# A change to a kernel

A Trainium2 kernel in raw Bass. Each change is traced through the code before it is run; then its result is given, and at the end why.

## The inputs

From the reference program:

~~~python
kernel_name = 'mk_seq_preln_d1_jaxref_r8_38cda3'
_drawn_inputs = setup_inputs
def setup_inputs(seed: int=0):
    np.random.seed(seed)
    _w = jnp.asarray
    def _L0_attn_setup():
        import jax, jax.numpy as jnp
        import numpy as np
        HEADS, D_MODEL, D_V = (16, 128, 64)
        D_K = D_MODEL // HEADS
        key = jax.random.key(seed)
        k1, k2, k3, k4, k5 = jax.random.split(key, 5)
        B, T = (2, 256)
        s = 1.0 / np.sqrt(D_MODEL)
        return {'x': jax.random.normal(k1, (B, T, D_MODEL), dtype=jnp.float32), 'Wq': jax.random.normal(k2, (D_MODEL, HEADS * D_K), dtype=jnp.float32) * s, 'Wk': jax.random.normal(k3, (D_MODEL, HEADS * D_K), dtype=jnp.float32) * s, 'Wv': jax.random.normal(k4, (D_MODEL, HEADS * D_V), dtype=jnp.float32) * s, 'Wo': jax.random.normal(k5, (HEADS * D_V, D_MODEL), dtype=jnp.float32) * (1.0 / np.sqrt(HEADS * D_V))}
    _L0_attn_in = _L0_attn_setup()
    def _L0_ffn_setup():
        import jax, jax.numpy as jnp
        import numpy as np
        NUM_EXPERTS = 8
        EXPERT_CAPACITY = 2.0
        key = jax.random.key(seed)
        k1, k2, k3, k4 = jax.random.split(key, 4)
        B, T, C, H, E = (4, 512, 128, 512, NUM_EXPERTS)
        x = jax.random.normal(k1, (B, T, C), jnp.float32)
        gate_w = jax.random.normal(k2, (C, E), jnp.float32) * 0.02
        w1 = jax.random.normal(k3, (E, C, H), jnp.float32) * 0.02
        w2 = jax.random.normal(k4, (E, H, C), jnp.float32) * 0.02
        return {'x': x, 'gate_w': gate_w, 'w1': w1, 'w2': w2}
    _L0_ffn_in = _L0_ffn_setup()
    _d = {'L0_attn_x': _L0_attn_in['x'], 'L0_attn_Wq': _L0_attn_in['Wq'], 'L0_attn_Wk': _L0_attn_in['Wk'], 'L0_attn_Wv': _L0_attn_in['Wv'], 'L0_attn_Wo': _L0_attn_in['Wo'], 'L0_ffn_gate_w': _L0_ffn_in['gate_w'], 'L0_ffn_w1': _L0_ffn_in['w1'], 'L0_ffn_w2': _L0_ffn_in['w2']}
    _x0 = _d['L0_attn_x']
    _d['L0_attn_x'] = jax.random.normal(jax.random.fold_in(jax.random.key(seed), 1), (16, 256, 128), dtype=_x0.dtype)
    del _x0
    return _d
def setup_inputs(seed=0):
    import zlib
    import numpy as np
    out = dict(_drawn_inputs(seed))
    spreads = {}
    factors = {'L0_ffn_gate_w': 5.358, 'L0_ffn_w1': 4.79, 'L0_ffn_w2': 4.711}
    for name, (base, spread) in spreads.items():
        noise = np.random.default_rng([zlib.crc32(name.encode()), seed]).standard_normal(out[name].shape)
        drawn = base * np.exp(spread * noise) if base else spread * noise
        out[name] = jnp.asarray(drawn.astype(out[name].dtype))
    for name, factor in factors.items():
        out[name] = (out[name] * factor).astype(out[name].dtype)
    return out
~~~

## The kernel

This version passes the check below. Parts that the changes do not touch are left out, as marked.

~~~python
import numpy as np
import concourse.bass as bass
from concourse import mybir
from contextlib import ExitStack
F32 = mybir.dt.float32
F32R = mybir.dt.float32r
BF16 = mybir.dt.bfloat16
U32 = mybir.dt.uint32
ALU = mybir.AluOpType
ACT = mybir.ActivationFunctionType
AX = mybir.AxisListType
P = 128
B, T, D = 16, 256, 128
TB = T // P
H, DK, DV = 16, 8, 64
HG = 4
G = H // HG
ROWS = P // HG
HALF = P // 2
UNITS = B * G
E, FF = 8, 512
CAP = 2 * T // E
HC = FF // P
EPS = 1e-5
MASKED = -1e30
RING = 2
EP = E // 2
QB = 4
LB = 2
LOADS = B // LB
LAST = B - QB
PASS = B // 2
STATIC = 10
SPLIT_UNITS = (60, 61, 62)
W1_UNITS = (59, 60, 61, 62)
TOP_UNITS = {**{u: (u - 45,) for u in range(45, 56)}, **{u: tuple(range(11 + 3 * (u - 56), 14 + 3 * (u - 56))) for u in range(56, 60)}}
GATHERED_AT = {1: (5,), 2: (6,), 3: (7,), 6: (8, 9), 7: (10, 11), 8: (12,), 9: (13,), 10: (14,), 11: (15,)}
def has(index, n):
    return not isinstance(index, int) or 0 <= index < n
def await_count(engine, sem, count):
    if not isinstance(count, int) or count > 0:
        engine.wait_ge(sem, count)
def bcast(ap, axis, n):
    ap = ap.unsqueeze(axis)
    shape = list(ap.shape)
    shape[axis] = n
    return ap.broadcast_to(shape)
def f32(ap):
    return ap.bitcast(F32)
def block_kernel(nc, x, w_q, w_k, w_v, w_o, gate_w, w1, w2, out):
    x_tiles = x.rearrange("b (t p) d -> p (b t) d", p=P)
    out_tiles = out.rearrange("b (t p) d -> p (b t) d", p=P)
    with ExitStack() as ctx:
        def sb(name, shape, dt=F32, scope=ctx):
            return scope.enter_context(nc.sbuf_tensor(name, shape, dt))
        def ps(name, shape):
            return ctx.enter_context(nc.psum_tensor(name, shape, F32))
        def sem(name):
            return ctx.enter_context(nc.semaphore(name))
        x_all = sb("x_all", [P, B * TB, D])
        xg_hi = sb("xg_hi", [P, B * TB, D], F32R)
        xg_lo = sb("xg_lo", [P, B * TB, D], F32R)
        gate_logit = sb("gate_logit", [P, B * TB, E])
        ident = sb("ident", [P, P])
        gate_sb = sb("gate_sb", [P, E])
        neg_half = sb("neg_half", [P, TB])
        eps_sb = sb("eps_sb", [P, TB])
        holds_wait = sb("holds_wait", [P, 1])
        holds_gelu = sb("holds_gelu", [P, 1])
        bn6 = sb("bn6", [P, TB, 6])
        mv1 = sb("mv1", [P, TB, 2])
        var1 = sb("var1", [P, TB])
        rstd1 = sb("rstd1", [P, TB])
        bn6b = sb("bn6b", [P, TB, 6])
        mv2 = sb("mv2", [P, TB, 2])
        var2 = sb("var2", [P, TB])
        rstd2 = sb("rstd2", [P, TB])
        neg_max = sb("neg_max", [P, RING, 2, HG])
        sums = sb("sums", [P, RING, 2, HG])
        inv = sb("inv", [P, RING, 2, HG])
        neg_top = sb("neg_top", [P, PASS * TB])
        shifted = sb("shifted", [P, PASS * TB, E])
        total = sb("total", [P, PASS * TB])
        inv_total = sb("inv_total", [P, PASS * TB])
        probs = sb("probs", [P, TB, PASS, E])
        left = sb("left", [HALF, T])
        top8 = sb("top8", [HALF, CAP // 8, 8])
        top_at = sb("top_at", [HALF, CAP // 8, 8], U32)
        tok_row = sb("tok_row", [HALF, CAP], BF16)
        tok_twice = sb("tok_twice", [HALF, 2, CAP])
        prob_twice = sb("prob_twice", [HALF, 2, CAP])
        slot_tok = sb("slot_tok", [P, EP, B])
        slot_prob = sb("slot_prob", [P, EP, B])
        tok_no = sb("tok_no", [P, TB])
        col_no = sb("col_no", [P, T], BF16)
        w2_first = sb("w2_first", [P, EP, HC, D])
        with nc.sbuf_tensor("w1_raw", [P, E, FF], F32) as w1_raw:
            pass
        w1_lo = sb("w1_lo", [P, E, FF], F32R)
        with ExitStack() as early:
            def sa(name, shape, dt=F32):
                return sb(name, shape, dt, early)
            k_diag_even = sa("k_diag_even", [P, G, HG, T], F32R)
            k_diag = [k_diag_even, sa("k_diag_odd", [P, G, HG, T], F32R)]
            qT = [sa(f"qT{r}", [P, G, T], F32R) for r in range(RING)]
            prob = [sa(f"prob{r}", [P, HG * 3 * P]) for r in range(RING)]
            probn = [sa(f"probn{r}", [P, HG * 3 * P]) for r in range(RING)]
            probT = [sa(f"probT{r}", [P, HG * 3 * P]) for r in range(RING)]
            v_odd = sa("v_odd", [P, TB, H * DV])
            v_sb = [sa("v_even", [P, TB, H * DV]), v_odd]
            wv_hi = sa("wv_hi", [P, H * DV], F32R)
            wv_lo = sa("wv_lo", [P, H * DV], F32R)
            qk_hi = sa("qk_hi", [P, 2, T], F32R)
            qk_lo = sa("qk_lo", [P, 2, T], F32R)
            ctxT = [sa(f"ctxT{r}", [P, 2, T]) for r in range(RING)]
            xn2 = sa("xn2", [P, TB, D])
            xn2T = sa("xn2T", [P, T])
            ident_bf = sa("ident_bf", [P, P], BF16)
            causal = sa("causal", [P, P], BF16)
            half_rows = sa("half_rows", [P, 2, P], BF16)
            half_masks = sa("half_masks", [P, 2, HALF], BF16)
            causal_halves = sa("causal_halves", [P, 2, HALF], BF16)
            low_rows_of = sa("low_rows_of", [P, 2, P], BF16)
            wo_sb = sa("wo_sb", [P, H * DV // P, D])
            wv_raw = sa("wv_raw", [P, H * DV])
            xT_hi = [sa(f"xT_hi{r}", [P, T], F32R) for r in range(RING)]
            xT_lo = [sa(f"xT_lo{r}", [P, T], F32R) for r in range(RING)]
            wqk_raw = sa("wqk_raw", [P, 2, H * DK])
            wqk_hi = sa("wqk_hi", [P, 2, H * DK], F32R)
            wqk_lo = sa("wqk_lo", [P, 2, H * DK], F32R)
            xn1 = sa("xn1", [P, TB, D])
            early_end = nc.sbuf_base
# ... lines 133 to 143 left out
        q_rows = nc.dram_tensor("q_rows", [H, 4, DK, T], F32).ap()
        k_rows = nc.dram_tensor("k_rows", [H, 4, DK, T], F32).ap()
        tok_rows = nc.dram_tensor("tok_rows", [P, CAP], BF16).ap()
# ... lines 147 to 161 left out
        def w2_of(e):
            return w2_first[:, e, :, :] if e < EP else w2_rest[:, e - EP, :, :]
        def out_ps_of(b):
            return out_ps if b < LAST else last_out_ps[b - LAST]
        def place_of(b):
            return place[b % RING][:, :, :] if b < B - RING else last_place[b % RING]
        XPARTS = (0, 1, 4, 8, 12, 16)
# ... lines 169 to 253 left out
        QK_STORES = 16 * 8
        QK_LOADS = 16 * (1 + HG)
        Q_HI, Q_LO = (0, q_rows, (0, 1)), (0, q_rows, (2, 3))
        K_HI, K_LO = (1, k_rows, (0, 2)), (1, k_rows, (1, 3))
        def store_rows(engine, source, rows):
            w, to, copies = rows
            for copy in copies:
                engine.dma_start(to[:, copy, :, :], f32(source[:, w, :])).then_inc(qk_stored, 16)
        def batches(engine, batch):
            for b in range(-2, B):
                batch(b, b % 2)
        def at(u, units):
            return isinstance(u, int) and u in units
# ... lines 267 to 269 left out
            def load_x(i):
                part = slice(XPARTS[i] * TB, XPARTS[i + 1] * TB)
                sp.dma_start(x_all[:, part, :], x_tiles[:, part, :]).then_inc(x_loaded[i], 16)
            def load_rows(b, groups, loaded):
                sp.dma_start(f32(qT[b % RING][:, groups, :]),
                             q_rows.rearrange("(j i) r d t -> (i r d) j t", j=G)[:, groups, :]).then_inc(loaded, 16)
                for i in range(HG):
                    sp.dma_start(f32(k_diag[b % RING][i * ROWS:(i + 1) * ROWS, groups, i, :]),
                                 k_rows.rearrange("(j i) r d t -> i (r d) j t", j=G)[i][:, groups, :]).then_inc(loaded, 16)
# ... lines 279 to 313 left out
            def store_toks(p):
                part = slice(p * HALF, (p + 1) * HALF)
                sp.wait_ge(row_ready[p], 1)
                sp.dma_start(tok_rows[part, :], tok_row[:, :]).then_inc(row_stored, 16)
                sp.wait_ge(row_stored, 16 * (p + 1))
            def load_toks(i):
                await_count(sp, pick_ready, (i - 1) * LB)
                if i < RING:
                    sp.wait_ge(qk_done, B)
                    sp.wait_ge(xT_done, B)
                    sp.wait_ge(w_lo, 3)
                sp.dma_start(toks[i % RING][:, :, :],
                             bcast(rows[i * LB:(i + 1) * LB, :], 0, P)).then_inc(toks_loaded[i], 16)
# ... lines 327 to 382 left out
            def norm_scale(b):
                pool.wait_ge(stats2, b + 1)
                nc.gpsimd.tensor_tensor(var2[:, :], mv2[:, :, 1], eps_sb[:, :], ALU.add).then_inc(var2_done, 1)
                pool.wait_ge(var2_done, b + 1)
                nc.gpsimd.tensor_tensor(rstd2[:, :], var2[:, :], neg_half[:, :], ALU.pow).then_inc(rstd2_done, 1)
            def split_w1(e):
                pool.wait_ge(w1_hi_done, e // 2 + 1)
                nc.gpsimd.tensor_tensor(w1_lo[:, e, :], w1_raw[:, e, :], f32(w1_hi[:, e, :]),
                                        ALU.subtract).then_inc(w1_ready, 1)
# ... lines 392 to 435 left out
        def _(act):
# ... lines 437 to 442 left out
            def zero_keys(r):
                act.wait_ge(consts, 4)
                for j in range(G):
                    last = nc.scalar.activation(k_diag[r][:, j, :, :].rearrange("p i t -> p (i t)"),
                                                eps_sb[:, 0:1].broadcast_to([P, HG * T]), ACT.Copy, scale=0.0)
                last.then_inc(zeroed, 1)
            zero_keys(0)
            def exps(r, block_, scores, keys, first, done):
                for i in range(HG):
                    last = nc.scalar.activation(
                        prob[r][:, first + i * keys:first + (i + 1) * keys], scores[:, i, :], ACT.Exp,
                        bias=neg_max[:, r, block_, i:i + 1], accum_out=sums[:, r, block_, i:i + 1])
                last.then_inc(done, 1)
            def copy_turned(w, rm):
                act.wait_ge(t_done, w * 3 + 1)
                await_count(act, ctx_done, w - 1)
                nc.scalar.activation(probT[rm][:, 0:512], t_ps[rm][:, :], ACT.Copy).then_inc(t_act, 1)
            def copy_turned_late(w, rm):
                act.wait_ge(t_done, w * 3 + 2)
                nc.scalar.activation(probT[rm][:, 512:1024], t_ps[1 - rm][:, :], ACT.Copy).then_inc(t_act, 1)
            def copy_xg(b):
                act.wait_ge(xn2_ready, b + 1)
                nc.scalar.activation(xg_hi[:, bass.ds(b * TB, TB), :], xn2[:, :, :], ACT.Copy).then_inc(xg_hi_done, 1)
            def split_w1(ep):
                pair = slice(2 * ep, 2 * ep + 2)
                if ep == 0:
                    act.wait_ge(w1_loaded, 16)
                    act.wait_ge(s1_done, UNITS - G)
                    act.wait_ge(s0_done, UNITS - G)
                nc.scalar.activation(w1_hi[:, pair, :], w1_raw[:, pair, :], ACT.Copy).then_inc(w1_hi_done, 1)
            def weights(p):
                act.wait_ge(route[p], 2)
                nc.scalar.activation(shifted[:, :, :], shifted[:, :, :], ACT.Exp).then_inc(weight_done[p], 1)
            def copy_xin(b):
                act.wait_ge(pick_done, b + 1)
                if b == 0:
                    act.wait_ge(s1_done, UNITS)
                    act.wait_ge(s0_done, UNITS)
                await_count(act, h_done, (b // QB - 1) * 16)
                nc.scalar.activation(xin_hi[b // QB % RING][:, :, b % QB, :], pick_ps[b % RING],
                                     ACT.Copy).then_inc(xin_hi_ready, 1)
            def gelu(n, k):
                act.wait_ge(h_done, 4 * n + k + 1)
                nc.scalar.activation(hT[n % RING][:, k // 2, 2 * (k % 2):2 * (k % 2) + 2, :],
                                     h_ps[k % 2], ACT.Gelu).then_inc(h_ready, 1)
            def split_y(m):
                act.wait_ge(y_ready, m + 1)
                if m == 0:
                    act.wait_ge(ctx_done, UNITS)
                    act.wait_ge(t_done, 3 * UNITS)
                await_count(act, out_done, (m // QB - 1) * QB)
                nc.scalar.activation(y_parts[m // QB % RING][:, :, m % EP, 0, :], y_sb[m % RING][:, :, :],
                                     ACT.Copy).then_inc(y_hi_ready, 1)
            def batch(b, par):
                for j in range(G):
                    u = b * G + j
                    r1, r2, rm = (j + 1) % RING, j % RING, (j + 1) % RING
                    if has(u + 1, UNITS):
                        act.wait_ge(max0, u + 2)
                        await_count(act, normed, u * 2)
                        exps(r1, 0, s0_ps, P, 0, exp0)
                    if j == 2 and has(b + 2, B):
                        act.wait_ge(xT_done, b + 3)
                        nc.scalar.activation(xT_hi[par][:, :], misc_ps[0][:, 0:T], ACT.Copy).then_inc(xT_hi_done, 1)
                    if j == 3 and has(b + 2, B):
                        act.wait_ge(qk_done, b + 3)
                        await_count(act, qk_stored, QK_STORES * (b + 2))
                        nc.scalar.activation(qk_hi[:, :, :], misc_ps[0][:, :].rearrange("p (a t) -> p a t", a=2),
                                             ACT.Copy).then_inc(qk_hi_done, 1)
                        if isinstance(b, int) and b == -2:
                            act.wait_ge(qk_hi_done, 1)
                            store_rows(act, qk_hi, K_HI)
                            act.wait_ge(wv_loaded, 16)
                            nc.scalar.activation(wv_hi[:, :], wv_raw[:, :], ACT.Copy).then_inc(w_hi, 1)
                            act.wait_ge(qk_lo_done, 1)
                            store_rows(act, qk_lo, K_LO)
                            zero_keys(1)
                    if has(u - 1, UNITS):
                        copy_turned(u - 1, rm)
                    if at(u, (63,)):
                        copy_xin(0)
                    if has(u + 1, UNITS):
                        act.wait_ge(max1, u + 2)
                        exps(r1, 1, s1_ps, T, HG * P, exp1)
                    if has(u - 1, UNITS):
                        copy_turned_late(u - 1, rm)
                    if at(u, (63,)):
                        copy_xin(1)
                    if has(u + 2, UNITS):
                        w, q = u + 2, (j + 2) % G
                        vb = par if j < 2 else 1 - par
                        act.wait_ge(v_done, w + 1)
                        await_count(act, ctx_done, w - q - G)
                        nc.scalar.activation(v_sb[vb][:, q % 2, (q // 2) * 512:(q // 2 + 1) * 512],
                                             misc_ps[0][:, :], ACT.Copy).then_inc(v_ready, 1)
                    if j == 1 and has(b - 2, B):
                        copy_xg(b - 2)
                    if at(u, (41,)):
                        weights(0)
                    if at(u, W1_UNITS):
                        split_w1(u - W1_UNITS[0])
            batches(act, batch)
            copy_turned(63, 1)
            copy_xin(2)
            copy_turned_late(63, 1)
            copy_xin(3)
            nc.scalar.activation(holds_gelu[:, :], eps_sb[:, 0:1], ACT.Gelu)
            copy_xg(B - 2)
            for ep in range(len(W1_UNITS), EP):
                split_w1(ep)
            for n in range(B + 2):
                for b in GATHERED_AT.get(n, ()):
                    copy_xin(b)
                m = n - 2
                if n < B:
                    if n == 0:
                        act.wait_ge(v_done, UNITS)
                    if n == 1:
                        act.wait_ge(wo_done, UNITS)
                        act.wait_ge(qk_stored, QK_STORES * B)
                    await_count(act, y_done, n - 1)
                    for k in range(4):
                        if k == 2 and has(m, B):
                            split_y(m)
                        gelu(n, k)
                        if n == 0 and k == 3:
                            copy_xin(4)
                        if n == 1 and k == 3:
                            copy_xg(B - 1)
                        if n == 2 and k == 3:
                            weights(1)
                elif has(m, B):
                    split_y(m)
        @block.vector
        def _(dve):
            def norm_stats(src, bn, mv, bn_done, bn_count, stats_done):
                nc.vector.memset(holds_wait[:, :], 0.0)
                for tb in range(TB):
                    last = nc.vector.bn_stats(bn[:, tb, :], src(tb))
                last.then_inc(bn_done, 1)
                dve.wait_ge(bn_done, bn_count)
                nc.vector.memset(holds_wait[:, :], 0.0)
                for tb in range(TB):
                    last = nc.vector.bn_aggr(mv[:, tb, :], bn[:, tb, :])
                last.then_inc(stats_done, 1)
            def norm(dst, src, mv, rstd, done):
                for tb in range(TB):
                    last = nc.vector.tensor_scalar(dst[:, tb, :], src(tb), mv[:, tb, 0:1], rstd[:, tb:tb + 1],
                                                   ALU.subtract, ALU.mult)
                last.then_inc(done, 1)
            def split_qk_weights():
                dve.wait_ge(w_hi, 2)
                nc.vector.scalar_tensor_tensor(out=wqk_lo[:, 0, :], in0=wqk_raw[:, 0, :], scalar=DK ** -0.5,
                                               in1=f32(wqk_hi[:, 0, :]), op0=ALU.mult, op1=ALU.subtract).then_inc(w_lo, 1)
                nc.vector.tensor_tensor(wqk_lo[:, 1, :], wqk_raw[:, 1, :], f32(wqk_hi[:, 1, :]),
                                        ALU.subtract).then_inc(w_lo, 1)
            def add_x(b):
                tiles = bass.ds(b * TB, TB)
                dve.wait_ge(wo_done, (b + 1) * G)
                nc.vector.tensor_tensor(x_all[:, tiles, :], misc_ps[1][:, 0:T].rearrange("p (t d) -> p t d", t=TB),
                                        x_all[:, tiles, :], ALU.add).then_inc(x1_ready, 1)
            def norm2_stats(b):
                dve.wait_ge(x1_ready, b + 1)
                await_count(dve, rstd2_done, b)
                norm_stats(lambda tb: x_all[:, b * TB + tb, :], bn6b, mv2, bn2_done, b + 1, stats2)
            def norm2(b):
                dve.wait_ge(rstd2_done, b + 1)
                await_count(dve, x2T_done, b)
                await_count(dve, xg_lo_done, b)
                norm(xn2, lambda tb: x_all[:, b * TB + tb, :], mv2, rstd2, xn2_ready)
            def copy_gate(b, source):
                dve.wait_ge(gate_done, b + 1)
                nc.vector.tensor_copy(gate_logit[:, bass.ds(b * TB, TB), :],
                                      source[:, 0:TB * E].rearrange("p (t e) -> p t e", t=TB)).then_inc(gate_ready, 1)
            def copy_x2T(b, source):
                dve.wait_ge(x2T_done, b + 1)
                await_count(dve, gate_done, b)
                nc.vector.tensor_copy(xn2T[:, :], source[:, 0:T]).then_inc(x2T_ready, 1)
            def split_xg(b):
                dve.wait_ge(xg_hi_done, b + 1)
                tiles = bass.ds(b * TB, TB)
                nc.vector.tensor_tensor(xg_lo[:, tiles, :], xn2[:, :, :], f32(xg_hi[:, tiles, :]),
                                        ALU.subtract).then_inc(xg_lo_done, 1)
            def copy_context(w, r):
                dve.wait_ge(ctx_done, w + 1)
                await_count(dve, wo_done, w - 1)
                nc.vector.tensor_copy(ctxT[r][:, :, :], ctx_ps[:, :, :]).then_inc(ctx_ready, 1)
            def copy_turned(w, rm):
                dve.wait_ge(t_done, w * 3 + 3)
                await_count(dve, ctx_done, w - 1)
                nc.vector.tensor_copy(probT[rm][:, 1024:1536], t_ps[rm][:, :]).then_inc(t_dve, 1)
            def shift_logits(p):
                logits = gate_logit[:, p * PASS * TB:(p + 1) * PASS * TB, :]
                dve.wait_ge(gate_ready, (p + 1) * PASS)
                nc.vector.tensor_reduce(out=neg_top[:, :], in_=logits, axis=AX.X, op=ALU.max,
                                        negate=True).then_inc(route[p], 1)
                dve.wait_ge(route[p], 1)
                nc.vector.tensor_tensor(shifted[:, :, :], logits, bcast(neg_top[:, :], 2, E),
                                        ALU.add).then_inc(route[p], 1)
            def softmax(p):
                dve.wait_ge(weight_done[p], 1)
                nc.vector.tensor_reduce(out=total[:, :], in_=shifted[:, :, :], axis=AX.X, op=ALU.add).then_inc(route[p], 1)
                dve.wait_ge(route[p], 3)
                nc.vector.reciprocal(inv_total[:, :], total[:, :]).then_inc(route[p], 1)
                dve.wait_ge(route[p], 4)
                if p == 1:
                    dve.wait_ge(probsT_done[0], 1)
                for tb in range(TB):
                    last = nc.vector.tensor_tensor(
                        probs[:, tb, :, :], shifted[:, :, :].rearrange("p (b t) e -> p t b e", t=TB)[:, tb, :, :],
                        bcast(inv_total[:, :].rearrange("p (b t) -> p t b", t=TB)[:, tb, :], 2, E), ALU.mult)
                last.then_inc(route[p], 1)
            def copy_probs(p, source):
                dve.wait_ge(probsT_done[p], 1)
                nc.vector.tensor_copy(left[:, :], source).then_inc(rounds[p], 1)
            def top_round(p, s):
                k, part = s // 3, s % 3
                if part == 0:
                    dve.wait_ge(rounds[p], 2 * k + 1)
                    nc.vector.max(out=top8[:, k, :], in_=left[:, :]).then_inc(rounds[p], 1)
                if part == 1:
                    dve.wait_ge(rounds[p], 2 * k + 2)
                    nc.vector.max_index(top_at[:, k, :], top8[:, k, :], left[:, :]).then_inc(found[p], 1)
                if part == 2:
                    dve.wait_ge(found[p], k + 1)
                    nc.vector.match_replace(out=left[:, :], in_to_replace=top8[:, k, :], in_values=left[:, :],
                                            imm_value=-1.0).then_inc(rounds[p], 1)
            def tops(p):
                dve.wait_ge(found[p], CAP // 8)
                at_ = top_at[:, :, :].rearrange("p k s -> p (k s)")
                if p == 1:
                    dve.wait_ge(row_stored, 16)
                    dve.wait_ge(twiceT_done[0], 1)
                nc.vector.tensor_copy(tok_row[:, :], at_).then_inc(row_ready[p], 1)
                nc.vector.tensor_copy(tok_twice[:, :, :], bcast(at_, 1, 2)).then_inc(twice_ready[p], 1)
                nc.vector.tensor_copy(prob_twice[:, :, :],
                                      bcast(top8[:, :, :].rearrange("p k s -> p (k s)"), 1, 2)).then_inc(twice_ready[p], 1)
            def slots(p):
                dve.wait_ge(twiceT_done[p], 1)
                for to, at_ in ((slot_tok, T), (slot_prob, T + HALF)):
                    by_pair = side_ps[:, at_:at_ + HALF].rearrange("p (b ep h) -> p h ep b", b=PASS, h=2)
                    for half in range(2):
                        rows = slice(half * CAP, (half + 1) * CAP)
                        nc.vector.tensor_copy(to[rows, :, p * PASS:(p + 1) * PASS],
                                              by_pair[rows, half, :, :]).then_inc(slots_ready[p], 1)
            def picks(b):
                if b % LB == 0:
                    dve.wait_ge(toks_loaded[b // LB], 16)
                if b == 0:
                    dve.wait_ge(numbered, 2)
                    dve.wait_ge(v_done, UNITS)
                await_count(dve, pick_done, b - 1)
                for tb in range(TB):
                    last = nc.vector.tensor_scalar(pick[b % RING][:, tb, :], toks[b // LB % RING][:, b % LB, :],
                                                   tok_no[:, tb:tb + 1], None, ALU.is_equal)
                last.then_inc(pick_ready, 1)
            def split_xin(b):
                dve.wait_ge(xin_hi_ready, b + 1)
                if b == QB:
                    dve.wait_ge(normed, 2 * UNITS)
                await_count(dve, h_done, (b // QB - 1) * 16)
                nc.vector.tensor_tensor(xin_lo[b // QB % RING][:, :, b % QB, :], pick_ps[b % RING],
                                        f32(xin_hi[b // QB % RING][:, :, b % QB, :]), ALU.subtract).then_inc(xin_lo_ready, 1)
            def placing(b):
                dve.wait_ge(slots_ready[b // PASS], 4)
                if b == 0:
                    dve.wait_ge(gate_done, B)
                    dve.wait_ge(wo_done, UNITS)
                    dve.wait_ge(s1_done, UNITS)
                    dve.wait_ge(xg_hi_done, B)
                    dve.wait_ge(xg_lo_done, B)
                for ep in range(EP):
                    last = nc.vector.tensor_scalar(place_of(b)[:, ep, :], col_no[:, :],
                                                   slot_tok[:, ep, b:b + 1], None, ALU.is_equal)
                last.then_inc(place_ready, 1)
            def add_out(b):
                tiles = slice(b * TB, (b + 1) * TB)
                dve.wait_ge(out_done, b + 1)
                nc.vector.tensor_tensor(x_all[:, tiles, :], out_ps_of(b)[:, :, 0, :], x_all[:, tiles, :],
                                        ALU.add).then_inc(out_hi_added, 1)
                dve.wait_ge(out_hi_added, b + 1)
                nc.vector.tensor_tensor(x_all[:, tiles, :], out_ps_of(b)[:, :, 1, :], x_all[:, tiles, :],
                                        ALU.add).then_inc(out_ready, 1)
            def scale_y(m):
                dve.wait_ge(slots_ready[m // QB * QB // PASS], 4)
                dve.wait_ge(y_done, m + 1)
                if m == 0:
                    dve.wait_ge(normed, 2 * UNITS)
                await_count(dve, y_lo_ready, m - 1)
                chances = slot_prob[:, m % EP, m // QB * QB:(m // QB + 1) * QB]
                nc.vector.tensor_tensor(y_sb[m % RING][:, :, :], y_ps, bcast(chances, 2, D), ALU.mult).then_inc(y_ready, 1)
            def batch(b, par):
                for j in range(G):
# ... lines 736 to 747 left out
                        nc.vector.tensor_copy(s0_ps[:, :, :], bcast(causal[:, :], 1, HG)).then_inc(filled0, 1)
                    if j == 0 and has(b + 2, B):
                        if isinstance(b, int) and b < 0:
                            dve.wait_ge(x_loaded[b + 2], 16)
                        if isinstance(b, int) and b == 2:
                            for i in range(2, len(XPARTS) - 1):
                                dve.wait_ge(x_loaded[i], 16)
                        norm_stats(lambda tb: x_all[:, (b + 2) * TB + tb, :], bn6, mv1, bn1_done, b + 3, stats1)
                    if j == 1 and isinstance(b, int) and b == -2:
                        split_qk_weights()
                    if j == 1 and has(b + 2, B):
                        dve.wait_ge(rstd1_done, b + 3)
                        await_count(dve, xT_done, b + 2)
                        norm(xn1, lambda tb: x_all[:, (b + 2) * TB + tb, :], mv1, rstd1, xn1_ready)
                    if j == 3 and has(b - 1, B):
                        norm2_stats(b - 1)
                    if j == 0 and has(b - 2, B):
                        norm2(b - 2)
                    if j == 0 and has(b - 3, B):
                        if at(u, (44,)):
                            dve.wait_ge(probsT_done[0], 1)
                        copy_gate(b - 3, misc_ps[0])
                        if at(u, (44,)):
                            copy_probs(0, misc_ps[0][0:HALF, T:2 * T])
                    if j == 1 and has(b - 2, B):
                        copy_x2T(b - 2, misc_ps[0])
                    if j == 2 and has(b + 2, B):
                        dve.wait_ge(xT_hi_done, b + 3)
                        nc.vector.tensor_tensor(xT_lo[par][:, :], misc_ps[0][:, 0:T], f32(xT_hi[par][:, :]),
                                                ALU.subtract).then_inc(xT_ready, 1)
                    if j == 3 and has(b + 2, B):
                        dve.wait_ge(qk_hi_done, b + 3)
                        nc.vector.tensor_tensor(qk_lo[:, :, :], misc_ps[0][:, :].rearrange("p (a t) -> p a t", a=2),
                                                f32(qk_hi[:, :, :]), ALU.subtract).then_inc(qk_lo_done, 1)
                        if isinstance(b, int) and b == -2:
                            dve.wait_ge(w_hi, 3)
                            nc.vector.tensor_tensor(wv_lo[:, :], wv_raw[:, :], f32(wv_hi[:, :]), ALU.subtract).then_inc(w_lo, 1)
                    if j == 2 and has(b - 2, B):
                        split_xg(b - 2)
                    if has(u - 2, UNITS):
                        copy_context(u - 2, r2)
                    if at(u, (63,)):
                        picks(2)
                    if has(u - 1, UNITS):
                        copy_turned(u - 1, rm)
                    if has(u + 2, UNITS):
                        dve.wait_ge(s0_done, u + 3)
                        nc.vector.tensor_reduce(out=neg_max[:, r2, 0, :], in_=s0_ps[:, :, :], axis=AX.X,
                                                op=ALU.max, negate=True).then_inc(max0, 1)
                    if at(u, (40,)):
                        shift_logits(0)
                    if at(u, (42,)):
                        softmax(0)
                    if at(u, TOP_UNITS):
                        for s in TOP_UNITS[u]:
                            top_round(0, s)
                    if at(u, (60,)):
                        tops(0)
                    if at(u, (61,)):
                        picks(0)
                    if at(u, (62,)):
                        picks(1)
                    if at(u, (63,)):
                        split_xin(0)
                        picks(3)
                        split_xin(1)
                    if has(u + 1, UNITS):
                        dve.wait_ge(exp1, u + 2)
                        nc.vector.reciprocal(inv[:, r1, 1, :], sums[:, r1, 1, :]).then_inc(inv1, 1)
            batches(dve, batch)
            copy_context(62, 0)
            split_xin(2)
            copy_turned(63, 1)
            picks(4)
            split_xin(3)
            copy_context(63, 1)
            picks(5)
            norm2(B - 2)
            dve.wait_ge(twiceT_done[0], 1)
            copy_gate(B - 3, side_ps)
            slots(0)
            split_xg(B - 2)
            copy_x2T(B - 2, side_ps)
            add_x(B - 1)
            norm2_stats(B - 1)
            split_xin(4)
            norm2(B - 1)
            for n in range(B + 2):
                if n == 1:
                    copy_gate(B - 2, side_ps)
                    split_xg(B - 1)
                    copy_x2T(B - 1, side_ps)
                if n == 2:
                    copy_gate(B - 1, side_ps)
                    shift_logits(1)
                for b in GATHERED_AT.get(n, ()):
                    if b + 1 != PASS and b + 1 < B:
                        picks(b + 1)
                    split_xin(b)
                if n == 3:
                    softmax(1)
                    copy_probs(1, side_ps[0:HALF, 0:T])
                    for s in range(0, 6):
                        top_round(1, s)
                if n == 4:
                    for s in range(6, 14):
                        top_round(1, s)
                if n == 5:
                    for s in range(14, 23):
                        top_round(1, s)
                    tops(1)
                b = n - 5
                if has(b, LAST):
                    add_out(b)
                b = n - 3
                if has(b, B - RING):
                    await_count(dve, out_done, b - 1)
                    placing(b)
                b = n
                if B - RING <= b < B:
                    dve.wait_ge(pick_done, B)
                    placing(b)
                if n == 5:
                    slots(1)
                    picks(PASS)
                m = n - 1
                if has(m, B):
                    scale_y(m)
            for b in range(LAST, B):
                add_out(b)
        @block.tensor
        def _(pe):
            pe.wait_ge(consts2, 3)
            def split_product(out_, w_h, w_l, x_h, x_l):
                nc.tensor.matmul(out_, w_h, x_h, start=True, stop=False)
                nc.tensor.matmul(out_, w_h, x_l, start=False, stop=False)
                return nc.tensor.matmul(out_, w_l, x_h, start=False, stop=True)
            def turn(w, rm):
                pe.wait_ge(normed, w * 2 + 2)
                q0 = probn[rm][:, 0:HG * P].rearrange("p (i k) -> p i k", i=HG)
                q1 = probn[rm][:, HG * P:].rearrange("p (i k) -> p i k", i=HG)
                for f in range(2):
                    await_count(pe, *((t_act, w * 2) if f == 0 else (t_dve, w)))
                    t = t_ps[rm if f == 0 else 1 - rm][:, :].rearrange("p (i q) -> p i q", i=2)
                    for i in range(2):
                        nc.tensor.transpose(t[:, i, 0:P], q0[:, 2 * f + i, :], ident[:, :])
                        last = nc.tensor.transpose(t[:, i, P:T], q1[:, 2 * f + i, 0:P], ident[:, :])
                    last.then_inc(t_done, 1)
            def turn_last(w, rm):
                pe.wait_ge(t_act, w * 2 + 1)
                q1 = probn[rm][:, HG * P:].rearrange("p (i k) -> p i k", i=HG)
                t = t_ps[rm][:, :].rearrange("p (i q) -> p i q", i=HG)
                for i in range(HG):
                    last = nc.tensor.transpose(t[:, i, :], q1[:, i, P:T], ident[:, :])
                last.then_inc(t_done, 1)
            def contexts(w, g, vb, r):
                pe.wait_ge(t_act, w * 2 + 2)
                pe.wait_ge(t_dve, w + 1)
                pe.wait_ge(v_ready, w - g + 2 * (g // 2) + 2)
                await_count(pe, ctx_ready, w)
                pt = probT[r]
                for pair in range(2):
                    for kb in range(TB):
                        for half in range(2):
                            i = 2 * pair + half
                            h = g * HG + i
                            rhs = (pt[:, i * T:(i + 1) * T] if kb == 0 else
                                   pt[:, HG * T + i * P:HG * T + (i + 1) * P])
                            last = nc.tensor.matmul(ctx_ps[half * DV:(half + 1) * DV, pair, kb * P:T],
                                                    v_sb[vb][:, kb, h * DV:(h + 1) * DV], rhs,
                                                    start=(kb == 0), stop=(kb == 1))
                last.then_inc(ctx_done, 1)
            def project(w, g, r):
                for tb in range(TB):
                    for c in range(2):
                        last = nc.tensor.matmul(misc_ps[1][:, tb * D:(tb + 1) * D], ctxT[r][:, c, tb * P:(tb + 1) * P],
                                                wo_sb[:, 2 * g + c, :], start=(g == 0 and tb == 0 and c == 0),
                                                stop=(g == G - 1 and c == 1), skip_group_check=True)
                last.then_inc(wo_done, 1)
            def gate(b, to):
                for tb in range(TB):
                    last = nc.tensor.matmul(to[:, tb * E:(tb + 1) * E], xn2T[:, tb * P:(tb + 1) * P],
                                            gate_sb[:, :], start=True, stop=True)
                last.then_inc(gate_done, 1)
            def turn_norms(b, to):
                for tb in range(TB):
                    last = nc.tensor.transpose(to[:, tb * P:(tb + 1) * P], xn2[:, tb, :], ident[:, :])
                last.then_inc(x2T_done, 1)
            def turn_probs(p, to):
                pe.wait_ge(route[p], 5)
                for tb in range(TB):
                    last = nc.tensor.transpose(to[:, tb * P:(tb + 1) * P], probs[:, tb, :, :].rearrange("p b e -> p (b e)"),
                                               ident[:, :])
                last.then_inc(probsT_done[p], 1)
            def turn_tops(p):
                pe.wait_ge(twice_ready[p], 2)
                nc.tensor.transpose(side_ps[:, T:T + HALF], tok_twice[:, :, :].rearrange("p h s -> p (h s)"), ident[0:HALF, 0:HALF])
                nc.tensor.transpose(side_ps[:, T + HALF:T + P], prob_twice[:, :, :].rearrange("p h s -> p (h s)"),
                                    ident[0:HALF, 0:HALF]).then_inc(twiceT_done[p], 1)
            def gather(b):
                pe.wait_ge(pick_ready, b + 1)
                if b < RING:
                    pe.wait_ge(*((v_ready, UNITS), (exp0, UNITS))[b])
                await_count(pe, xin_lo_ready, b - 1)
                for tb in range(TB):
                    for part in (xg_hi, xg_lo):
                        last = nc.tensor.matmul(pick_ps[b % RING], part[:, b * TB + tb, :], pick[b % RING][:, tb, :],
                                                start=(tb == 0 and part is xg_hi), stop=(tb == TB - 1 and part is xg_lo))
                last.then_inc(pick_done, 1)
            def hidden(n, k):
                quarter = n // QB
                if k == 0:
                    if n < EP:
                        pe.wait_ge(w1_ready, 2 * n + 2)
                    pe.wait_ge(xin_hi_ready, (quarter + 1) * QB)
                    pe.wait_ge(xin_lo_ready, (quarter + 1) * QB)
                    if n == 0:
                        pe.wait_ge(exp1, UNITS)
                e = 2 * (n % EP) + k // 2
                await_count(pe, h_ready, 4 * n + k - 1)
                for c in range(2):
                    at_ = slice((2 * (k % 2) + c) * P, (2 * (k % 2) + c + 1) * P)
                    xh = xin_hi[quarter % RING][:, e, :, :].rearrange("p b s -> p (b s)")
                    xl = xin_lo[quarter % RING][:, e, :, :].rearrange("p b s -> p (b s)")
                    to = h_ps[k % 2][:, c, :]
                    nc.tensor.matmul(to, w1_hi[:, e, at_], xh, start=True, stop=False)
                    nc.tensor.matmul(to, w1_hi[:, e, at_], xl, start=False, stop=False)
                    last = nc.tensor.matmul(to, w1_lo[:, e, at_], xh, start=False, stop=True)
                last.then_inc(h_done, 1)
# ... lines 977 to 991 left out
            def out_product(b, pairs):
                for tb in range(TB):
                    for ep in pairs:
                        last = nc.tensor.matmul(out_ps_of(b)[:, tb, :, :], place_of(b)[:, ep, tb * P:(tb + 1) * P],
                                                y_parts[b // QB % RING][:, b % QB, ep, :, :],
                                                start=(ep == 0 and (b < LAST or tb == 0)), stop=(ep == EP - 1),
                                                skip_group_check=b >= LAST)
                return last
            def batch(b, par):
                for j in range(G):
# ... lines 1002 to 1040 left out
                        await_count(pe, gate_ready, b - 2 if has(b - 3, B) else 0)
                        turn_norms(b - 2, misc_ps[0])
                    if j == 2 and has(b + 2, B):
                        pe.wait_ge(xn1_ready, b + 3)
                        await_count(pe, v_ready, u + 2)
                        for tb in range(TB):
                            last = nc.tensor.transpose(misc_ps[0][:, tb * P:(tb + 1) * P], xn1[:, tb, :], ident[:, :])
                        last.then_inc(xT_done, 1)
                    if has(u - 2, UNITS):
                        w, g = u - 2, (j - 2) % G
                        vb = par if j >= 2 else 1 - par
                        contexts(w, g, vb, r2)
                    if has(u - 3, UNITS):
                        w, g = u - 3, (j - 3) % G
                        pe.wait_ge(ctx_ready, w + 1)
                        if g == 0:
                            await_count(pe, x1_ready, b)
                        if isinstance(u, int) and w == 0:
                            pe.wait_ge(wo_loaded, 32)
                        project(w, g, rm)
                    if has(u - 1, UNITS):
                        turn_last(u - 1, rm)
                    if at(u, (62,)):
                        gather(0)
                    if at(u, (63,)):
                        gather(1)
                    if has(u + 2, UNITS):
                        w, q = u + 2, (j + 2) % G
                        xb = par if j < 2 else 1 - par
                        if isinstance(u, int) and u == -2:
                            pe.wait_ge(w_hi, 3)
                            pe.wait_ge(w_lo, 3)
                        await_count(pe, v_ready, w)
                        if at(u, (44,)):
                            pe.wait_ge(rounds[0], 1)
                        if j == 0:
                            await_count(pe, gate_ready, b - 2 if has(b - 3, B) else 0)
                        if j == 1:
                            await_count(pe, x2T_ready, b - 1 if has(b - 2, B) else 0)
                        if j == 2 and has(b + 2, B):
                            pe.wait_ge(xT_ready, b + 3)
                        if j == 3 and has(b + 2, B):
                            pe.wait_ge(qk_lo_done, b + 3)
                        toks = slice((q % 2) * P, (q % 2 + 1) * P)
                        cols = slice((q // 2) * 512, (q // 2 + 1) * 512)
                        split_product(misc_ps[0][:, :], xT_hi[xb][:, toks], xT_lo[xb][:, toks],
                                      wv_hi[:, cols], wv_lo[:, cols]).then_inc(v_done, 1)
                    if has(u + 2, UNITS):
                        q, kb = (j + 2) % G, par if j < 2 else 1 - par
                        if isinstance(u, int) and u == -2:
                            pe.wait_ge(first_loaded, QK_LOADS)
                        elif j == 2 or (isinstance(u, int) and u == -1):
                            pe.wait_ge(qk_loaded, QK_LOADS * (b + 2))
                        await_count(pe, filled0, u + 2)
                        if isinstance(u, int) and u == -2:
                            nc.tensor.matmul(s0_ps[:, :, :], ident_bf[:, :], bcast(causal[:, :], 1, HG), start=True, stop=True)
                        nc.tensor.matmul(s0_ps[:, :, :], qT[kb][:, q, 0:P], k_diag[kb][:, q, :, 0:P], start=False, stop=True,
                                         skip_group_check=True).then_inc(s0_done, 1)
            batches(pe, batch)
            turn(63, 1)
            gather(2)
            contexts(62, 2, 1, 0)
            pe.wait_ge(ctx_ready, 62)
            project(61, 1, 1)
            turn_last(63, 1)
            gather(3)
            contexts(63, 3, 1, 1)
            hidden(0, 0)
            hidden(0, 1)
            pe.wait_ge(ctx_ready, 63)
            project(62, 2, 0)
            pe.wait_ge(x2T_ready, B - 2)
            pe.wait_ge(t_act, 2 * UNITS)
            gate(B - 3, side_ps)
            turn_tops(0)
            hidden(0, 2)
            pe.wait_ge(ctx_ready, 64)
            project(63, 3, 1)
            hidden(0, 3)
            pe.wait_ge(gate_ready, B - 2)
            pe.wait_ge(slots_ready[0], 4)
            pe.wait_ge(xn2_ready, B - 1)
            turn_norms(B - 2, side_ps)
            gather(4)
            for n in range(1, B + 2):
                for b in GATHERED_AT.get(n, ()):
                    gather(b)
                if has(n, B):
                    hidden(n, 0)
                    hidden(n, 1)
                    if n == 1:
                        pe.wait_ge(x2T_ready, B - 1)
                        gate(B - 2, side_ps)
                    hidden(n, 2)
                    hidden(n, 3)
                if n == 3:
                    pe.wait_ge(gate_ready, B)
                    turn_probs(1, side_ps[0:HALF, 0:T])
                if n == 1:
                    pe.wait_ge(gate_ready, B - 1)
                    pe.wait_ge(xn2_ready, B)
                    turn_norms(B - 1, side_ps)
                b = n - 5
                if has(b, LAST):
                    pe.wait_ge(place_ready, b + 1)
                    pe.wait_ge(y_lo_ready, (b // QB + 1) * EP)
                    if b == 0:
                        pe.wait_ge(ctx_ready, UNITS)
                    await_count(pe, out_ready, b)
                    out_product(b, range(EP)).then_inc(out_done, 1)
                m = n - 1
                if has(m, B):
                    expert_out(m)
                if n == 1:
                    pe.wait_ge(x2T_ready, B)
                    gate(B - 1, side_ps)
                if n == 5:
                    turn_tops(1)
            pe.wait_ge(xin_hi_ready, B)
            pe.wait_ge(xin_lo_ready, B)
            pe.wait_ge(slots_ready[1], 4)
            pe.wait_ge(x1_ready, B)
            pe.wait_ge(y_lo_ready, B - 1)
            pe.wait_ge(place_ready, B)
            for b in range(LAST, B):
                out_product(b, range(EP - 1))
            pe.wait_ge(y_lo_ready, B)
            for b in range(LAST, B):
                out_product(b, [EP - 1]).then_inc(out_done, 1)
INPUTS = ["L0_attn_x", "L0_attn_Wq", "L0_attn_Wk", "L0_attn_Wv", "L0_attn_Wo",
          "L0_ffn_gate_w", "L0_ffn_w1", "L0_ffn_w2"]
def kernel(**inputs):
    import concourse.bacc as bacc
    from concourse.bass_utils import run_bass_kernel_spmd
    nc = bacc.Bacc("TRN2", target_bir_lowering=False, num_devices=1)
    arrays, aps = {}, []
    for name in INPUTS:
        a = np.ascontiguousarray(inputs[name])
        arrays[f"in_{name}"] = a
        aps.append(nc.dram_tensor(f"in_{name}", a.shape, mybir.dt.from_np(a.dtype), kind="ExternalInput").ap())
    result = nc.dram_tensor("out_0", [B, T, D], F32, kind="ExternalOutput").ap()
    block_kernel(nc, *aps, result)
    r = run_bass_kernel_spmd(nc, [arrays], core_ids=[0])
    return r.results[0]["out_0"]
~~~

## The check

Each version is built for the chip and then run in the instruction-level simulator with its race detector on. The run must end, and the outputs must be finite and agree with the reference within bounds. A version can fail by a data race, a semaphore race, a deadlock, NaN or inf, wrong values, a read of memory that it has not written, or a refusal by the build. The simulator fills memory that was never written with NaN and refuses most reads of bytes that still belong to an earlier tile.

## Change 1, to the kernel above

~~~diff
--- before.py
+++ after.py
@@ -31,10 +31,11 @@
 LAST = B - QB
 PASS = B // 2
 STATIC = 10
+GATHERED_AFTER = {6: (8, 9), 7: (10, 11)}
 SPLIT_UNITS = (60, 61, 62)
 W1_UNITS = (59, 60, 61, 62)
 TOP_UNITS = {**{u: (u - 45,) for u in range(45, 56)}, **{u: tuple(range(11 + 3 * (u - 56), 14 + 3 * (u - 56))) for u in range(56, 60)}}
-GATHERED_AT = {1: (5,), 2: (6,), 3: (7,), 6: (8, 9), 7: (10, 11), 8: (12,), 9: (13,), 10: (14,), 11: (15,)}
+GATHERED_AT = {1: (5,), 2: (6,), 3: (7,), 8: (12,), 9: (13,), 10: (14,), 11: (15,)}
 def has(index, n):
     return not isinstance(index, int) or 0 <= index < n
 def await_count(engine, sem, count):
@@ -571,6 +572,8 @@
                             copy_xg(B - 1)
                         if n == 2 and k == 3:
                             weights(1)
+                    for b in GATHERED_AFTER.get(n, ()):
+                        copy_xin(b)
                 elif has(m, B):
                     split_y(m)
         @block.vector
@@ -870,6 +873,9 @@
                 if n == 5:
                     slots(1)
                     picks(PASS)
+                for b in GATHERED_AFTER.get(n, ()):
+                    picks(b + 1)
+                    split_xin(b)
                 m = n - 1
                 if has(m, B):
                     scale_y(m)
@@ -1133,6 +1139,8 @@
                         gate(B - 2, side_ps)
                     hidden(n, 2)
                     hidden(n, 3)
+                for b in GATHERED_AFTER.get(n, ()):
+                    gather(b)
                 if n == 3:
                     pe.wait_ge(gate_ready, B)
                     turn_probs(1, side_ps[0:HALF, 0:T])
~~~

### Trace

1. The hunks, in order.
 - Constants: `GATHERED_AFTER = {6: (8, 9), 7: (10, 11)}` is new, and keys 6 and 7 leave `GATHERED_AT`.
 - ACT: `copy_xin(8..11)` moves from before the gelus of n=6 and n=7 to after them. It reads `pick_ps`, writes `xin_hi`, waits `pick_done` and `h_done`, and increments `xin_hi_ready`.
 - DVE: `picks(b + 1)` and `split_xin(b)` move from before `add_out(n-5)` and `placing(n-3)` to after them and before `scale_y(n-1)`. Touched: `pick`, `xin_lo`, `pick_ready`, `xin_lo_ready`.
 - PE: `gather(b)` moves from before `hidden(n, 0)` to after `hidden(n, 3)`, still before `out_product(n-5)`. Touched: `pick_ps`, `pick_done`.

2. Names and counts. `GATHERED_AFTER` is defined at module level before use. Batches 8 to 11 still appear once on each engine. The sequence of picks is 0 to 5 before the loop, 6 at n=1, 7 at n=2, none at n=3 (`b + 1 != PASS`), 8 at n=5 through `picks(PASS)`, then 9, 10 at n=6 and 11, 12 at n=7. At n=8, b=12 gives `picks(13)`. No pick is lost or repeated.

3. Is the reuse of `xin_hi` and `xin_lo` slots still guarded? Batch 8 has quarter 2, slot 0. `await_count(act, h_done, (b // QB - 1) * 16)` asks for 16, meaning hidden 0 to 3 are complete, which were the readers of quarter 0. The same wait stands in `split_xin`. The new consumer is `hidden(8, 0)`, which waits `(quarter + 1) * QB` = 12 on both ready semaphores. Batches 8 to 11 end in n=7, before it. These waits travel with the functions, so slot reuse is covered.

4. ACT at n=6: `gelu(6,0)`, `gelu(6,1)`, `split_y(4)`, `gelu(6,2)`, `gelu(6,3)`, `copy_xin(8)`. The gelus need `h_done` 25 to 28 from PE's `hidden(6, k)`, now issued ahead of the gathers. `hidden(6, 0)` needs `xin_hi_ready` and `xin_lo_ready` of 8, supplied by batches 0 to 7 at n=3 or before. `split_y(4)` needs `y_ready` 5 from `scale_y(4)` at the end of DVE's n=5. That part can progress.

5. Does DVE reach n=6? At n=5 `add_out(0)` waits `out_done` 1. PE's n=5 has no gather, and its `out_product(0)` waits `place_ready` 1 (`placing(0)`, DVE n=3) and `y_lo_ready` 4. `slots(1)` waits for `turn_tops(1)` at the end of PE's n=5. `picks(8)` then brings `pick_ready` to 9. This trip is unchanged by the diff; `expert_out` is left out in part and is not touched.

6. PE at n=6, after `hidden(6, 3)`: `gather(8)` waits `pick_ready` 9, met by `picks(8)`, and `xin_lo_ready` 7, met. `gather(9)` then waits `pe.wait_ge(pick_ready, b + 1)`, that is 10. Only `picks(9)` can supply the tenth increment. After the gathers comes `b = n - 5` = 1 with `out_product(1, ...).then_inc(out_done, 1)`.

7. DVE at n=6: `GATHERED_AT.get(6)` is now empty, so the first work is `add_out(1)`, since `has(1, 12)` holds. It begins with `dve.wait_ge(out_done, b + 1)`, that is 2. Then `placing(3)`, and only afterwards `picks(9)`. Could `out_done` already be 2? Its printed increments are one per batch: batch 0 at n=5, batch 1 at n=6. It stands at 1.

8. The two meet. PE holds in `gather(9)` for `pick_ready` 10, which lies behind `add_out(1)` in DVE's stream. DVE holds in `add_out(1)` for `out_done` 2, which lies behind `gather(9)` in PE's stream. Each engine runs its own instruction stream and a wait blocks what follows it, so neither advances. In the old order `picks(9)` preceded `add_out(1)` on DVE, leaving no such cycle.

9. Does another engine break it? ACT can finish `copy_xin(8)` after `gather(8)`, then stops in `copy_xin(9)` on `pick_done` 10. It increments neither `pick_ready` nor `out_done`. The SP lines are partly left out; the printed `load_toks` only waits on `pick_ready`. n=7 has the same shape (`gather(10)` has its pick planned at n=6, while `gather(11)` needs `picks(11)` behind `add_out(2)`), but is never reached.

10. Weighing: slot guards and counts hold, and no unordered access was found in the moved code. The PE and DVE cycle at n=6 does not depend on timing. The forecast is a deadlock between `gather(9)` and `add_out(1)`.

Verdict before the run: it deadlocks (chance of passing: 2 in 100).

### Result

The version deadlocked.

~~~text
DeadlockException: Deadlock detected!
simulate(): machine quiescent with 18 timeline(s) still parked — deadlock:
  core 0 I-2414: parked on SemWait { wait: SyncWait { sync_type: semaphore, id: 191, ant_name: Some("pick_done"), wait_mode: sem_ge_imm, wait_value: Some(10), wait_reg: None }, receive_overhead_ns: 4 }
  core 0 I-376: parked on SemWait { wait: SyncWait { sync_type: semaphore, id: 190, ant_name: Some("pick_ready"), wait_mode: sem_ge_imm, wait_value: Some(10), wait_reg: None }, receive_overhead_ns: 0 }
  core 0 I-4350: parked on SemWait { wait: SyncWait { sync_type: semaphore, id: 201, ant_name: Some("out_done"), wait_mode: sem_ge_imm, wait_value: Some(2), wait_reg: None }, receive_overhead_ns: 7 }
  core 0 I-8412: parked on SemWait { wait: SyncWait { sync_type: semaphore, id: 190, ant_name: Some("pick_ready"), wait_mode: sem_ge_imm, wait_value: Some(10), wait_reg: None }, receive_overhead_ns: 12 }
  core 0 I-943: parked on SemWait { wait: SyncWait { sync_type: semaphore, id: 198, ant_name: Some("y_hi_ready"), wait_mode: sem_ge_imm, wait_value: Some(6), wait_reg: None }, receive_overhead_ns: 35 }
[cut]
~~~

## Trying a fix

Step 8 found it. `pick_ready` 10 is `gather(9)` on PE, `out_done` 2 is `add_out(1)` on DVE, and `pick_done` 10 is `copy_xin(9)`; the message is cut. A repair must issue `out_product(n - 5)` before the late gathers, which also cures n=7.

~~~diff
--- before.py
+++ after.py
@@ -1140,6 +1140,4 @@
                     hidden(n, 2)
                     hidden(n, 3)
-                for b in GATHERED_AFTER.get(n, ()):
-                    gather(b)
                 if n == 3:
                     pe.wait_ge(gate_ready, B)
@@ -1157,4 +1155,6 @@
                     await_count(pe, out_ready, b)
                     out_product(b, range(EP)).then_inc(out_done, 1)
+                for b in GATHERED_AFTER.get(n, ()):
+                    gather(b)
                 m = n - 1
                 if has(m, B):
~~~

At n=6 `out_product(1)` needs only `place_ready` 2, `y_lo_ready` 4 and `out_ready` 1, all from earlier iterations. It frees `add_out(1)`, then `placing(3)` and `picks(9)`, so `gather(9)` can run; n=7 follows the same order. Counts and slot guards stay. The remaining risk is a wait in the left-out `expert_out` or a bank shared by the reordered products; `expert_out` still follows the gathers, so this weighs little. Chance of passing: 93 in 100.

The patched version passed the check.

The run confirms that the check passes with both PE hunks together, though not on a chip. The patch cures the cycle; its cost is that the late gathers now stand behind `out_product(n - 5)` and its waits. "A repair must issue `out_product(n - 5)`" first is false: issuing `picks(9)` ahead of `add_out(1)` on DVE would also break the cycle at n = 6, and `picks(11)` ahead of `add_out(2)` the one at n = 7. Two lines are parked on `pick_ready` 10: besides `gather(9)`, the other is likely `load_toks(6)`, whose place in the SP stream is left out.

## Why change 1 failed

The rule is that two in-order streams deadlock when each waits for an increment that stands behind the other's wait. It follows from the code's wait order and from the Trainium skill's architecture page: each engine has its own instruction stream, synchronised only by semaphores. Before the change DVE issued the picks ahead of `add_out(n - 5)`, which protected these waits. A chip would hang on them too.

The trace in hindsight. The forecast of a deadlock was right, and steps 6 to 8 decided it.

Step 9 has one false detail: "the printed `load_toks` only waits on `pick_ready`". For i below `RING` it also waits `qk_done`, `xT_done` and `w_lo`, and every call increments `toks_loaded[i]`. The conclusion holds, since it increments neither `pick_ready` nor `out_done`.

Step 5 rested partly on the left-out `expert_out`; the result confirms that n = 6 was reached. The n = 7 cycle in step 9 was not run in the failing version. The patched version removes it, because `out_product(2)` precedes `gather(11)`, so `add_out(2)` can finish and `picks(11)` can follow.

To carry over. When an increment or a wait for it is moved in its engine's stream, list the other waits that the increment now stands behind, and check that none is fed, directly or through other engines, from behind the wait for that increment.
